# A change to a kernel

A Trainium2 kernel in raw Bass. Each change is traced through the code before it is run; then its result is given, and at the end why.

## The inputs

From the reference program:

~~~python
kernel_name = 'mk_prb_d2_jaxref_r4_18b752'
~~~

The reference program's inputs, by name, type and shape:

~~~text
L0_attn_x: float32 [8, 512, 256]
L0_attn_W_DKV: float32 [256, 64]
L0_attn_W_UK: float32 [64, 256]
L0_attn_W_UV: float32 [64, 256]
L0_attn_W_UQ: float32 [256, 256]
L0_attn_W_O: float32 [256, 256]
L0_ffn_w1_w: float32 [1024, 256]
L0_ffn_w1_s: float32 [1024]
L0_ffn_w2_w: float32 [1024, 256]
L0_ffn_w2_s: float32 [1024]
L0_ffn_h1_w: float32 [1024, 1024]
L0_ffn_h1_s: float32 [1024]
L0_ffn_h2_w: float32 [1024, 1024]
L0_ffn_h2_s: float32 [1024]
L0_ffn_w3_w: float32 [256, 1024]
L0_ffn_w3_s: float32 [256]
L1_attn_Wqkv: float32 [768, 256]
L1_attn_Wout: float32 [256, 256]
L1_attn_Wpos: float32 [16, 4]
L1_attn_coeffs: float32 [4, 101]
L1_ffn_controller: float32 [256, 16, 4]
L1_ffn_f1: float32 [256, 16, 4, 64]
L1_ffn_f2: float32 [16, 4, 64, 256]
L1_ffn_bias: float32 [16, 4, 64]
~~~

## The kernel

This version passes the check below. Parts that the changes do not touch are left out, as marked.

~~~python
from contextlib import ExitStack
import numpy as np
import concourse.bass as bass
from concourse import mybir
F32 = mybir.dt.float32
F32R = mybir.dt.float32r
BF16 = mybir.dt.bfloat16
ALU = mybir.AluOpType
ACT = mybir.ActivationFunctionType
AX_X = mybir.AxisListType.X
P = 128
B, T, D = 8, 512, 256
KD = D // P
TT = T // P
H, HD = 16, 16
PAIRS = H // 2
QUADS = H // 4
HROWS = P // 2
# ... lines 19 to 22 left out
E = NE * ES
# ... lines 24 to 29 left out
UW = 2 * T - P
class Tally:
    def __init__(self, sem, per=0, grant=0, unit=1):
        self.sem, self.per, self.grant, self.unit = sem, per * unit, grant * unit, unit
# ... lines 34 to 61 left out
def clears(sp, tallies):
    numbers = sorted(tally.sem.num for tally in tallies)
    first = 0
    for n in range(1, len(numbers) + 1):
        if n == len(numbers) or numbers[n] != numbers[n - 1] + 1:
            sp.sem_clear(range(numbers[first], numbers[n - 1] + 1))
            first = n
def latent_attention(nc, x_d, out_d, xh_d, xl_d, w, c, sems, front):
    with ExitStack() as ctx:
        def sb(name, shape, dt=F32):
            return ctx.enter_context(nc.sbuf_tensor(f"l0_{name}", shape, dt))
        tallies = []
        def sem(name, per=0, grant=0, unit=1):
            tallies.append(Tally(sems.enter_context(nc.semaphore(f"l0_{name}")), per, grant, unit))
            return tallies[-1]
        STEPS, LAG, RING = 32, 13, 4
# ... lines 78 to 96 left out
        prob = sb("prob", [P, RING, 4, T])
        minus = prob[0:2].rearrange("r u a t -> r (u a) t")[:, 0:PAIRS]
# ... lines 99 to 119 left out
        a_ps, a_max = sem("a_ps", STEPS), sem("a_max", STEPS)
        m_ps, tops_ready = sem("m_ps", QUADS), sem("tops_ready", QUADS)
        b_ps, p_exp, p_done = sem("b_ps", STEPS), sem("p_exp", STEPS), sem("p_done", STEPS)
        value_ps, o_copied, ot_ps = sem("value_ps", QUADS * TT), sem("o_copied", QUADS), sem("ot_ps", 2)
# ... lines 124 to 130 left out
        def later(s):
            return -(s // STEPS), s % STEPS
        placed = [[] for s in range(STEPS)]
# ... lines 134 to 157 left out
        for g in range(QUADS):
            off, s = later(8 * g + 9)
            placed[s].append(("maxima", off, g))
            off, s = later(8 * g + 8 + LAG - STEPS)
            placed[s].append(("stack", off, g))
        for s in range(STEPS):
            STEADY += placed[s]
            STEADY.append(("prob", 0 if s >= LAG else -1, (s - LAG) % STEPS))
            STEADY.append(("score", 0, s))
        LAST_READ = {"score": a_max, "prob": p_exp, "x_turn": xt_full, "v": v_ready, "qk": qk_copied,
                     "heads_turn": mix_ready, "mix_turn": mt_full, "out": out_ready}
        READS = {"heads_turn": 2}
        USES = [e for e in STEADY if e[0] in LAST_READ]
        assert len(USES) % 3 == 0
        def slot(kind, n):
            return slots[[(u[0], u[2]) for u in USES].index((kind, n)) % 3]
# ... lines 174 to 190 left out
        def wait(eng, tally, k, b):
            value = tally.at(k, b)
            if not isinstance(value, int) or value > 0:
                eng.wait_ge(tally.sem, value)
        def hold(eng, held, tally, k, b):
            wait(eng, tally, k, b)
# ... lines 197 to 207 left out
        def load_stack(eng, n, pr):
            src = parts[64 * (n % 2) + 32 * pr:64 * (n % 2) + 32 * pr + 32, n // 2].bitcast(F32)
            for s, (first, step) in enumerate(((1, 1), (0, 2), (1, 2))):
                eng.dma_start(stacks[s:P:4, :, 2 * n + pr].bitcast(F32),
                              src[:, first:first + step + 1:step]).then_inc(stack_in[n][pr].sem, 16)
        def head(a, rows=HROWS):
            return slice(a * HROWS, a * HROWS + rows)
        with nc.Block() as block:
            @block.sync
            def _(sp):
# ... lines 218 to 220 left out
                def emit(kind, b, n, i):
# ... lines 222 to 230 left out
                    if kind == "stack":
                        hold(sp, held_sp, low_ready, n // 2 + 1, b)
                        hold(sp, held_sp, b_ps, 8 * n + 8, b - 1)
# ... lines 234 to 261 left out
            def _(pool):
                def emit(kind, b, n, i):
# ... lines 264 to 279 left out
                    if kind == "prob":
                        g, j, pr, wide, q0 = prob_of(n)
                        hold(pool, held_pool, p_exp, n + 1, b)
                        blk = prob[:, n // 2 % RING, 2 * pr:2 * pr + 2, j * P:(j + 1) * P]
# ... lines 284 to 290 left out
            def _(act):
# ... lines 292 to 302 left out
                act.copy(half_b[:], half[:]).then_inc(half_ready.sem, 1)
# ... lines 304 to 308 left out
                def emit(kind, b, n, i):
                    if kind == "x_copy" and opening(b):
                        wait(act, xt_ps, 1, b)
                        act.copy(xh[:], slot("x_turn", 0)[:]).then_inc(xh_ready.sem, 1)
                    elif kind == "x_copy":
                        wait(act, xt_ps, 1, b)
                        wait(act, xl_ready, 1, b - 1)
                        act.copy(x_full[:], slot("x_turn", 0)[:]).then_inc(xt_full.sem, 1)
                    if kind == "latent_top":
                        wait(act, c_ps, 1, b)
                        act.copy(top[:], m_bank[:]).then_inc(c_top.sem, 1)
                    if kind == "qk_copy" and opening(b):
                        wait(act, qk_ps, n + 1, b)
                        act.copy(parts[:, n, 1:3], slot("qk", n)[:]).then_inc(high_ready.sem, 1)
                    elif kind == "qk_copy":
                        wait(act, qk_ps, n + 1, b)
                        wait(act, low_ready, n, b)
                        act.copy(qk_full[:], slot("qk", n)[:]).then_inc(qk_copied.sem, 1)
# ... lines 327 to 329 left out
                    if kind == "v":
                        wait(act, v_ps, 1, b)
                        wait(act, value_ps, QUADS * TT, b - 1)
                        act.copy(vals[:, :, 0:HD], slot(kind, 0)[:].rearrange("p a (n d) -> p (a n) d", d=HD))\
                           .then_inc(v_ready.sem, 1)
                    if kind == "prob":
                        g, j, pr, wide, q0 = prob_of(n)
                        wait(act, b_ps, n + 1, b)
                        if pr == 0:
                            wait(act, value_ps, n // 2 + 1 - RING, b)
                        act.activation(prob[:, n // 2 % RING, 2 * pr:2 * pr + 2, j * P:T],
                                       slot(kind, n)[:, :, j * P - q0:wide], ACT.Exp).then_inc(p_exp.sem, 1)
# ... lines 342 to 346 left out
                    if kind == "heads_copy":
                        wait(act, value_ps, TT * n + TT, b)
                        wait(act, ot_ps, n // 2, b)
                        act.copy(o_sb[:, n % 2], o_bank[:]).then_inc(o_copied.sem, 1)
                    if kind == "mix_copy" and closing(b):
                        wait(act, mt_ps, 1, b)
                        wait(act, ml_ready, 1, b - 1)
                        act.copy(mixt[:, 0], slot("mix_turn", 0)[:]).then_inc(mh_ready.sem, 1)
                    elif kind == "mix_copy":
                        wait(act, mt_ps, 1, b)
                        wait(act, ml_ready, 1, b - 1)
                        act.copy(mix_full[:], slot("mix_turn", 0)[:]).then_inc(mt_full.sem, 1)
                    if kind == "out":
# ... lines 360 to 363 left out
                        act.copy(out_sb[:].rearrange("p (a t) d -> p a (t d)", a=2), slot(kind, 0)[:])\
                           .then_inc(out_ready.sem, 1)
                    if kind == "store":
                        wait(act, out_ready, 1, b)
                        last = isinstance(b, int) and b == B - 1
                        act.dma_start(out_d[b].rearrange("(t p) d -> p t d", p=P), out_sb[:])\
                           .then_inc(front.attn_saved.sem if last else out_saved.sem, 16)
                turns(act, emit)
            @block.vector
            def _(dve):
# ... lines 374 to 389 left out
                def emit(kind, b, n, i):
# ... lines 391 to 394 left out
                    if kind == "ln_rstd":
# ... lines 396 to 399 left out
                        dve.tensor_scalar(var_eps[:], moments[:, :, 1], EPS, None, ALU.add).then_inc(eps_done.sem, 1)
# ... lines 401 to 406 left out
                    if kind == "x_high" and opening(b):
                        wait(dve, xh_ready, 1, b)
                        dve.tensor_tensor(xl[:], slot("x_turn", 0)[:], xh[:].bitcast(F32), ALU.subtract)\
# ... lines 410 to 416 left out
                    if kind == "latent_low":
# ... lines 418 to 420 left out
                        dve.scalar_tensor_tensor(cs[:], top[:].bitcast(F32), c_low, m_bank[:],
                                                 ALU.mult, ALU.add).then_inc(c_ready.sem, 1)
                    if kind == "qk_high" and opening(b):
                        wait(dve, high_ready, n + 1, b)
                        dve.tensor_tensor(parts[:, n, 0:4:3], slot("qk", n)[:], parts[:, n, 1:3].bitcast(F32),
# ... lines 426 to 436 left out
                    if kind == "mix_high" and closing(b):
                        wait(dve, mh_ready, 1, b)
                        dve.tensor_tensor(mixt[:, 1], slot("mix_turn", 0)[:], mixt[:, 0].bitcast(F32), ALU.subtract)\
# ... lines 440 to 445 left out
                    if kind == "score":
                        g, pr, t, wide = score_of(n)
                        wait(dve, a_ps, n + 1, b)
                        dve.tensor_reduce(peak[:, g, :, pr, t], slot(kind, n)[:, :, 0:(t + 1) * P], AX_X, ALU.max)\
# ... lines 450 to 453 left out
                    if kind == "heads_norm":
                        wait(dve, ot_ps, n + 1, b)
                        src = slot("heads_turn", n)[:].rearrange("p g (t a d) -> p g t a d", t=TT, a=4)
# ... lines 457 to 472 left out
            def _(pe):
                def claim(kind, n, i):
                    names = [(u[0], u[2]) for u in USES]
                    at = names.index((kind, n))
                    for m in range(at - 3, at - len(USES) - 1, -3):
                        before, off, k = USES[m]
                        bb = i + off - (1 if m < 0 else 0)
                        if there(bb):
                            wait(pe, LAST_READ[before], READS.get(before, 1) * (k + 1), bb)
# ... lines 482 to 487 left out
                def emit(kind, b, n, i):
# ... lines 489 to 519 left out
                    if kind == "score":
# ... lines 521 to 531 left out
                        for part in range(2):
                            for a in range(2):
                                r, first = head(a), part * HROWS
                                ins = pe.matmul(out[:, a, t * P + first:(t + 1) * P], half_b[r, part, 0],
                                                half_b[r, part, 1, first:P], start=False, stop=part == 1,
# ... lines 537 to 545 left out
                    if kind == "prob":
# ... lines 547 to 554 left out
                        ins.then_inc(b_ps.sem, 1)
                    if kind == "value":
# ... lines 557 to 564 left out
                        for a in range(4):
                            v0 = (j * H + 4 * g + a) * (HD + 1)
                            ins = pe.matmul(o_bank[32 * a:32 * a + 32, j * P:T], vals_sb[:, v0:v0 + 32],
                                            prob[:, n % RING, a, j * P:T], start=(j == 0), stop=(j == TT - 1),
                                            skip_group_check=True)
                        ins.then_inc(value_ps.sem, 1)
# ... lines 571 to 600 left out
def biased_attention(nc, x_d, out_d, xh_d, xl_d, xn_d, w, c, sems, used, x_stored):
    with ExitStack() as ctx:
        def sb(name, shape, dt=F32):
            return ctx.enter_context(nc.sbuf_tensor(f"l1_{name}", shape, dt))
        tallies = []
        def sem(name, per=0, grant=0, unit=1):
            tallies.append(Tally(sems.enter_context(nc.semaphore(f"l1_{name}")), per, grant, unit))
            return tallies[-1]
        STEPS, LAG, RING, TAKEN = 32, 12, 4, 3
        names = ("q", "k", "v")
        x_in, xn = sb("x_in", [P, TT, D]), sb("xn", [P, TT, D])
        raw_all = sb("raw", [P, 4, KD, D])
        raw = {n: raw_all[:, m] for m, n in enumerate(names + ("o",))}
        wq, wk, wv, wo = (sb(f"w{n}", [P, 2, KD, D], F32R) for n in ("q", "k", "v", "o"))
        mix = sb("mix", [P, TT, D])
        ident, power = sb("ident", [P, P]), sb("power", [P, TT])
        stats, moments = sb("stats", [P, TT, 6]), sb("moments", [P, TT, 2])
        var_eps, rstd, shift = sb("var_eps", [P, TT]), sb("rstd", [P, TT]), sb("shift", [P, TT])
        bias = sb("bias", [P, H, UW])
        out_sb = sb("out_sb", [P, TT, D])
        inv, peak = sb("inv", [P, QUADS, TT, 4]), sb("peak", [P, QUADS, 2, 2, TT])
        sb("spare", [P, 96])
        stacks = sb("stacks", [P, 2, PAIRS, T], F32R)
        xh, xl = sb("xh", [P, KD, T], F32R), sb("xl", [P, KD, T], F32R)
        parts = sb("parts", [P, 2, 4, T], F32R)
        tops = sb("tops", [NE, QUADS, P], F32R)
        vals_sb = sb("vals", [P, TT * H * (HD + 1) + 32])
        vals = vals_sb[:, 0:TT * H * (HD + 1)].rearrange("p (n d) -> p n d", n=TT * H)
        prob = sb("prob", [P, RING, 4, T])
        minus = prob[0:2, 2, 0]
        o_sb = sb("o_sb", [P, 2, T])
        mixt = sb("mixt", [P, 2, KD, T], F32R)
        slots = [ctx.enter_context(nc.psum_tensor(f"l1_slot{j}", [P, 2, T], F32)) for j in range(3)]
        single, o_bank = (ctx.enter_context(nc.psum_tensor(f"l1_{n}", [P, T], F32)) for n in ("single", "o_bank"))
    consts_in, w_in = sem("consts_in", unit=16), {n: sem(f"w_in_{n}", unit=16) for n in names + ("o",)}
    bias_in = [sem(f"bias_in{g}", unit=16) for g in range(QUADS)]
    blank, keyed, ones_ready, w_high, w_ready = \
        sem("blank"), sem("keyed", unit=16), sem("ones_ready"), sem("w_high"), sem("w_ready")
    x_loaded, x_saved = sem("x_loaded", 1, unit=16), sem("x_saved", 2, unit=16)
    xn_saved = sem("xn_saved", 1, unit=16)
    stats_done, moments_done, xn_ready = sem("stats_done", TT), sem("moments_done", TT), sem("xn_ready", TT)
    shift_ready = sem("shift_ready")
    eps_done, rstd_ready = sem("eps_done", 1), sem("rstd_ready", 1)
    xt_ps, xh_ready, xl_ready = sem("xt_ps", KD), sem("xh_ready", KD), sem("xl_ready", KD)
    v_ps, v_ready = sem("v_ps", 2), sem("v_ready", 2)
    qk_ps, high_ready, low_ready = sem("qk_ps", 4), sem("high_ready", 4), sem("low_ready", 4)
    stack_in = [[sem(f"stack_in{g}{pr}", 3, unit=16) for pr in range(2)] for g in range(QUADS)]
    tops_in = [sem(f"tops_in{g}", 2, unit=16) for g in range(QUADS)]
# ... lines 649 to 655 stand in the diff
    out_ps, out_ready = sem("out_ps", TT // 2), sem("out_ready", TT // 2)
    out_saved = sem("out_saved", 1, grant=1, unit=16)
    held_sp, held_dve = sem("held_sp"), sem("held_dve")
    STEADY = []
    def later(s):
        return -(s // STEPS), s % STEPS
    placed = [[] for s in range(STEPS)]
    for g in range(QUADS):
        for j in range(TT):
            off, s = later(8 * g + 2 * j + 4 + TAKEN + LAG)
            placed[s].append(("value", off, TT * g + j))
        placed[s].append(("heads_copy", off, g))
        off, s = later(8 * g + 9)
        placed[s].append(("maxima", off, g))
        off, s = later((29, 30, 41, 44)[g] - STEPS)
        placed[s].append(("stack", off, g))
    for g, s in enumerate((32, 35, 43, 52)):
        off, s = later(s)
        placed[s] += [("heads_turn", off, g), ("heads_norm", off, g)]
    for s, *events in ((0, ("x_load", 1, 0)), (17, ("v", 0, 0)), (18, ("v", 0, 1)),
                       (3, ("ln_stats", 1, 0)), (4, ("ln_stats", 1, 1)), (5, ("ln_stats", 1, 2)),
                       (6, ("ln_stats", 1, 3)), (7, ("ln_rstd", 1, 0)),
                       (12, ("ln", 1, 0)), (13, ("ln", 1, 1)), (14, ("ln", 1, 2)), (15, ("ln", 1, 3)),
                       (18, ("x_turn", 1, 0)), (19, ("x_turn", 1, 1)), (21, ("qk", 1, 0)), (26, ("qk", 1, 1)),
                       (5, ("qk", 0, 2)), (7, ("qk", 0, 3)), (23, ("mix_turn", -1, 0)), (28, ("mix_turn", -1, 1)),
                       (30, ("out", -1, 0)), (31, ("out", -1, 1), ("store", -1, 0))):
        placed[s] += events
    for s in range(STEPS):
        STEADY += placed[s]
        lows = [("qk_low", off, n) for kind, off, n in placed[s] if kind == "qk"]
        STEADY.append(("prob", 0 if s >= LAG else -1, (s - LAG) % STEPS))
        at = s - LAG - TAKEN
        STEADY.append(("prob_exp", 0 if at >= 0 else -1, at % STEPS))
        STEADY.append(("score", 0, s))
        STEADY += lows
    LAST_READ = {"score": a_max, "prob": None, "v": v_ready, "out": out_ready,
                 "maxima": tops_ready, "x_turn": xl_ready, "qk": low_ready, "heads_turn": mix_ready, "mix_turn": ml_ready}
    PAIRED = [e for e in STEADY if e[0] in ("score", "prob") or e[0] == "v" and e[2] == 0]
    PLACE, turn_of = {}, 0
    for kind, off, n in PAIRED:
        PLACE[kind, n], turn_of = turn_of, (turn_of + 1) % 3
        if (kind, n) == ("score", 17):
# ... lines 698 to 711 stand in the diff
        if not opening(b) or n >= 2:
            return single[:]
        return slots[2 if kind == "x_turn" else 0][:, n]
    def there(b):
        return not isinstance(b, int) or 0 <= b < B
    def turns(eng, emit):
        def turn(i):
            for kind, off, n in STEADY:
                if there(i + off):
                    emit(kind, i + off, n, i)
        for i in range(-1, B + 1):
            turn(i)
    def opening(b):
        return isinstance(b, int) and b == 0
    def wait(eng, tally, k, b):
        value = tally.at(k, b)
        if not isinstance(value, int) or value > 0:
            eng.wait_ge(tally.sem, value)
    def hold(eng, held, tally, k, b):
        wait(eng, tally, k, b)
        if not isinstance(b, int):
            eng.sem_inc(held.sem, 1)
    def score_of(n):
        return n // 8, n // 4 % 2, n % 4
    def prob_of(n):
        return n // 8, n // 2 % 4, n % 2
    def shared(b, n):
        return opening(b) and n < 2
    def load_stack(eng, n, pr):
        src = parts[64 * (n % 2) + 32 * pr:64 * (n % 2) + 32 * pr + 32, n // 2].bitcast(F32)
        for s, (first, step) in enumerate(((1, 1), (0, 2), (1, 2))):
            eng.dma_start(stacks[s:P:4, :, 2 * n + pr].bitcast(F32),
                          src[:, first:first + step + 1:step]).then_inc(stack_in[n][pr].sem, 16)
    def head(a, rows=HROWS):
# ... lines 746 to 755 stand in the diff
            sp.dma_start(bias[:, h], rising).then_inc(bias_in[g].sem, 16)
    def open_sp(sp):
        sp.dma_start(x_in[:], x_d[0].rearrange("(t p) d -> p t d", p=P)).then_inc(x_loaded.sem, 16)
        for dst, src in ((power, c["c_pow"]), (ident, c["c_ident"])):
            sp.dma_start(dst[:], src).then_inc(consts_in.sem, 16)
        for name, ap in w["loads"]:
            for dst, src in w["place"](name, raw[name], ap):
                sp.dma_start(dst, src).then_inc(w_in[name].sem, 16)
        sp.dma_start(raw["o"], w["wo"].rearrange("(k p) n -> p k n", p=P)).then_inc(w_in["o"].sem, 16)
        for g in range(QUADS - 1):
            load_bias(sp, g)
    def open_pool(pool):
        pool.wait_ge(consts_in.sem, 16 * 2)
        pool.wait_ge(eps_done.sem, 1)
        pool.tensor_tensor(rstd[:], var_eps[:], power[:], ALU.pow).then_inc(rstd_ready.sem, 1)
        pool.memset(stacks[:, 0].bitcast(F32), 0.0).then_inc(blank.sem, 1)
    def open_act(act):
        for name in names + ("o",):
            act.wait_ge(w_in[name].sem, 16)
            act.activation({"q": wq, "k": wk, "v": wv, "o": wo}[name][:, 0], raw[name], ACT.Copy,
                           scale=HD ** -0.5 if name == "k" else 1.0).then_inc(w_high.sem, 1)
        act.wait_ge(shift_ready.sem, 1)
        for t in range(TT):
            act.activation(xn[:, t], x_in[:, t], ACT.Identity, bias=shift[:, t:t + 1],
                           scale=rstd[:, t:t + 1]).then_inc(xn_ready.sem, 1)
    def open_dve(dve):
        dve.wait_ge(x_loaded.sem, 16)
        for t in range(TT):
            dve.bn_stats(stats[:, t], x_in[:, t]).then_inc(stats_done.sem, 1)
        for t in range(TT):
            dve.wait_ge(stats_done.sem, t + 1)
            dve.bn_aggr(moments[:, t], stats[:, t]).then_inc(moments_done.sem, 1)
        dve.wait_ge(moments_done.sem, TT)
        dve.tensor_scalar(var_eps[:], moments[:, :, 1], EPS, None, ALU.add).then_inc(eps_done.sem, 1)
        dve.wait_ge(rstd_ready.sem, 1)
        dve.scalar_tensor_tensor(shift[:], moments[:, :, 0], -1.0, rstd[:], ALU.mult, ALU.mult)\
           .then_inc(shift_ready.sem, 1)
    def low_weights(dve, first):
        for m, (name, dst) in tuple(enumerate((("q", wq), ("k", wk), ("v", wv), ("o", wo))))[first:first + 2]:
# ... lines 795 to 800 left out
    with nc.Block() as block:
        @block.sync
        def _(sp):
            def emit(kind, b, n, i):
# ... lines 805 to 816 left out
                if kind == "stack":
                    hold(sp, held_sp, low_ready, n // 2 * 2 + 2, b)
                    hold(sp, held_sp, b_ps, 8 * n + 8, b - 1)
                    if n == 0 and isinstance(b, int) and b == 0:
                        sp.wait_ge(keyed.sem, 16)
                    for pr in range(1 if shared(b, n) else 2):
                        load_stack(sp, n, pr)
                if kind == "store" and b != B - 1:
                    wait(sp, out_ready, TT // 2, b)
                    sp.dma_start(out_d[b].rearrange("(t p) d -> p t d", p=P), out_sb[:]).then_inc(out_saved.sem, 16)
                if kind == "maxima":
                    wait(sp, tops_ready, n + 1, b)
                    for a in range(2):
                        row = head(a).stop - 1
                        dst = stacks[row:row + 1, 0, 2 * n:2 * n + 2].rearrange("o r (t c) -> o (r t) c", c=P)
                        sp.dma_start(dst.bitcast(F32), tops[8 * a:8 * a + 8, n].bitcast(F32))\
                          .then_inc(tops_in[n].sem, 16)
            sp.wait_ge(blank.sem, 3)
            sp.dma_start(stacks[HROWS - 1:P:HROWS, 1].bitcast(F32), minus.unsqueeze(1).to_broadcast([2, PAIRS, T])).then_inc(keyed.sem, 16)
            load_bias(sp, QUADS - 1)
            turns(sp, emit)
            sp.wait_ge(x_saved.sem, x_saved.at(2, B - 1))
            sp.wait_ge(xn_saved.sem, xn_saved.at(1, B - 1))
            clears(sp, used)
            sp.wait_ge(v_ready.sem, v_ready.at(1, B - 1))
            for g in range(QUADS):
                for pr in range(2):
                    sp.wait_ge(stack_in[g][pr].sem, stack_in[g][pr].at(3, B - 1))
            next_opening.sp(sp)
        @block.gpsimd
        def _(pool):
            def emit(kind, b, n, i):
                if kind == "ln_rstd" and not opening(b):
                    wait(pool, eps_done, 1, b)
                    nc.gpsimd.tensor_tensor(rstd[:], var_eps[:], power[:], ALU.pow).then_inc(rstd_ready.sem, 1)
                if kind == "ln" and not opening(b):
                    if n == 0:
                        wait(pool, xn_saved, 1, b - 1)
                        wait(pool, xt_ps, KD, b - 1)
# ... lines 856 to 866 stand in the diff
            pool.wait_ge(ones_ready.sem, 1)
            pool.memset(vals[:, :, HD:HD + 1], 1.0).then_inc(ones_ready.sem, 1)
            turns(pool, emit)
        @block.scalar
        def _(act):
            act.sem_inc(out_saved.sem, 16)
            def emit(kind, b, n, i):
                if kind == "x_turn":
                    wait(act, xt_ps, n + 1, b)
                    if n == 0:
                        wait(act, x_saved, 2, b - 1)
                    act.copy(xh[:, n], bank(kind, n, b)).then_inc(xh_ready.sem, 1)
                if kind == "qk":
                    wait(act, qk_ps, n + 1, b)
                    if n % 2 == 0:
                        for g in (n, n + 1):
                            for pr in range(2):
                                wait(act, stack_in[g][pr], 3, b - 1)
                    act.copy(parts[:, n // 2, 1 + n % 2], bank(kind, n, b)).then_inc(high_ready.sem, 1)
                if kind == "v":
                    wait(act, v_ps, n + 1, b)
                    if opening(b):
                        act.wait_ge(ones_ready.sem, 2)
                    wait(act, value_ps, QUADS * TT, b - 1)
                    half = vals[:, TT // 2 * H * n:TT // 2 * H * (n + 1), 0:HD]
                    act.copy(half, slot(kind, 0)[:, n].rearrange("p (n d) -> p n d", d=HD)).then_inc(v_ready.sem, 1)
# ... lines 893 to 903 stand in the diff
                    if n == 0:
                        act.wait_ge(keyed.sem, 16)
                    load_stack(act, n, 1)
                if kind == "heads_copy":
                    wait(act, value_ps, TT * n + TT, b)
                    wait(act, ot_ps, n - 1, b)
                    act.copy(o_sb[:, n % 2], o_bank[:, ::-1]).then_inc(o_copied.sem, 1)
                if kind == "store" and b == B - 1:
                    wait(act, out_ready, TT // 2, b)
                    act.dma_start(out_d[b].rearrange("(t p) d -> p t d", p=P), out_sb[:]).then_inc(out_saved.sem, 16)
                if kind == "mix_turn":
                    wait(act, mt_ps, n + 1, b)
                    act.copy(mixt[:, 0, n], single[:]).then_inc(mh_ready.sem, 1)
                if kind == "out":
                    if n == 0:
                        wait(act, out_saved, 1, b - 1)
                    wait(act, out_ps, n + 1, b)
                    act.copy(out_sb[:, 2 * n:2 * n + 2].rearrange("p t d -> p (t d)"), single[:])\
                       .then_inc(out_ready.sem, 1)
            turns(act, emit)
        @block.vector
        def _(dve):
            def emit(kind, b, n, i):
                if kind in ("ln_stats", "ln_rstd") and opening(b):
                    return
                if kind == "ln_stats":
                    if n == 0:
                        wait(dve, x_loaded, 1, b)
                    dve.bn_stats(stats[:, n], x_in[:, n]).then_inc(stats_done.sem, 1)
                if kind == "ln_rstd":
                    for t in range(TT):
                        hold(dve, held_dve, stats_done, t + 1, b)
                        dve.bn_aggr(moments[:, t], stats[:, t]).then_inc(moments_done.sem, 1)
                    wait(dve, moments_done, TT, b)
                    dve.tensor_scalar(var_eps[:], moments[:, :, 1], EPS, None, ALU.add).then_inc(eps_done.sem, 1)
                if kind == "x_turn":
                    wait(dve, xh_ready, n + 1, b)
                    dve.tensor_tensor(xl[:, n], bank(kind, n, b), xh[:, n].bitcast(F32), ALU.subtract).then_inc(xl_ready.sem, 1)
                    if n == KD - 1 and opening(b):
                        low_weights(dve, 2)
                if kind == "qk_low":
                    wait(dve, high_ready, n + 1, b)
                    dve.tensor_tensor(parts[:, n // 2, n % 2 * 3], bank("qk", n, b), parts[:, n // 2, 1 + n % 2].bitcast(F32),
                                      ALU.subtract).then_inc(low_ready.sem, 1)
                if kind == "mix_turn":
                    wait(dve, mh_ready, n + 1, b)
                    dve.tensor_tensor(mixt[:, 1, n], single[:], mixt[:, 0, n].bitcast(F32), ALU.subtract)\
                       .then_inc(ml_ready.sem, 1)
                if kind == "score":
                    g, pr, t = score_of(n)
                    if n % 8 == 0 and isinstance(b, int) and b == 0:
                        dve.wait_ge(bias_in[g].sem, 16 * 4)
                    hold(dve, held_dve, a_ps, n + 1, b)
                    for a in range(2):
                        src = slot(kind, n)[:, a]
# ... lines 959 to 968 stand in the diff
                if kind == "heads_norm":
                    wait(dve, ot_ps, n + 1, b)
                    src = single[:].rearrange("p (t a d) -> p t a d", t=TT, a=4)
                    dve.reciprocal(inv[:, n], src[:, :, :, HD]).then_inc(inv_ready.sem, 1)
                    wait(dve, inv_ready, n + 1, b)
                    dst = mix[:].rearrange("p t (g a d) -> p t g a d", g=QUADS, a=4)[:, :, n]
                    dve.tensor_tensor(dst, src[:, :, :, 0:HD], inv[:, n].unsqueeze(3).to_broadcast([P, TT, 4, HD]),
                                      ALU.mult).then_inc(mix_ready.sem, 1)
            low_weights(dve, 0)
            turns(dve, emit)
            next_opening.dve(dve)
        @block.tensor
        def _(pe):
            def claim(uses, same, kind, n, i):
                at = [(u[0], u[2]) for u in uses].index((kind, n))
                for m in range(at - 1, at - len(uses) - 1, -1):
                    before, off, k = uses[m]
                    if not same(before, k):
# ... lines 987 to 993 stand in the diff
                return slot(kind, n)
            def claim_single(kind, n, i):
                claim(SINGLE, lambda before, k: True, kind, n, i)
            def product(out, pairs):
                for m, (left, right) in enumerate(pairs):
                    ins = pe.matmul(out, left, right, start=(m == 0), stop=(m == len(pairs) - 1))
                return ins
            def emit(kind, b, n, i):
                if kind == "x_turn":
                    if not opening(b):
                        claim_single(kind, n, i)
                    wait(pe, xn_ready, TT, b)
                    for t in range(TT):
                        ins = pe.transpose(bank(kind, n, b)[:, t * P:(t + 1) * P], xn[:, t, n * P:(n + 1) * P], ident[:])
                    ins.then_inc(xt_ps.sem, 1)
                if kind == "qk":
                    if opening(b):
                        pe.wait_ge(w_ready.sem, 2)
                    if not opening(b) or n >= 2:
                        claim_single(kind, n, i)
                    weight, cut = (wk if n % 2 else wq), slice(n // 2 * P, (n // 2 + 1) * P)
                    wait(pe, xl_ready, KD, b)
                    product(bank(kind, n, b), [(weight[:, p, k, cut], (xl if q else xh)[:, k]) for k in range(KD)
                                        for p, q in PARTS]).then_inc(qk_ps.sem, 1)
                if kind == "v":
                    if opening(b):
                        pe.wait_ge(w_ready.sem, 3)
                    out = claim_pair(kind, 0, i) if n == 0 else slot(kind, 0)
                    for t in range(2 * n, 2 * n + 2):
                        ins = product(out[:, n, (t % 2) * D:(t % 2 + 1) * D],
                                      [((xl if q else xh)[:, k, t * P:(t + 1) * P], wv[:, p, k])
                                       for k in range(KD) for p, q in PARTS])
                    ins.then_inc(v_ps.sem, 1)
                if kind == "score":
                    g, pr, t = score_of(n)
                    if n == 0 and opening(b):
                        wait(pe, low_ready, 2, b)
# ... lines 1031 to 1043 left out
                if kind == "prob":
# ... lines 1045 to 1052 left out
                    ins.then_inc(b_ps.sem, 1)
                if kind == "value":
# ... lines 1055 to 1062 left out
                    for a in range(4):
                        v0 = (j * H + 4 * g + a) * (HD + 1)
                        ins = pe.matmul(o_bank[32 * a:32 * a + 32, :], vals_sb[:, v0:v0 + 32],
                                        prob[:, n % RING, a], start=(j == 0), stop=(j == TT - 1),
                                        skip_group_check=True)
                    ins.then_inc(value_ps.sem, 1)
# ... lines 1069 to 1104 left out
        for dst, src in zip((self.wpos, self.coeffs), self.sources):
# ... lines 1106 to 1126 left out
class Layers:
    NAMES = ("w1", "w2", "h1", "h2", "w3")
    def __init__(self, nc, ctx, tag, low_too):
        self.low_too, self.tallies = low_too, []
        def sem(name, per=0, grant=0, unit=1):
            self.tallies.append(Tally(ctx.enter_context(nc.semaphore(f"{tag}_{name}")), per, grant, unit))
            return self.tallies[-1]
        self.sem = sem
# ... lines 1135 to 1138 left out
        self.scaled, self.added, self.out_done = sem("scaled", 2), sem("added", 1), sem("out_done", 2)
# ... lines 1140 to 1144 left out
    def pool_batch(self, pool, i, t):
        for n in range(3 * KH):
            layer, o = n // KH, n % KH
            if n == 2 * KH:
                pool.wait_ge(self.x_in_s.sem, self.x_in_s.at(2, i))
                pool.tensor_tensor(t.x_in[:], t.x_in[:], t.attn[:], ALU.add).then_inc(self.added.sem, 1)
# ... lines 1151 to 1173 left out
    def dve_batch(self, dve, i, t, beside, rows_ahead=None):
        for n in range(3 * KH):
            layer, o = n // KH, n % KH
            if layer == 0:
                dve.wait_ge(self.t_done.sem, self.t_done.at(o + 1, i))
                dve.scalar_tensor_tensor(t.gated[:, o % 2], t.tanh[:, o % 2], 1.0, t.gates[o % 3][:],
                                         ALU.add, ALU.mult).then_inc(self.half_gated.sem, 1)
# ... lines 1181 to 1192 left out
        for m in range(2):
# ... lines 1194 to 1197 left out
            dve.wait_ge(self.added.sem, self.added.at(1, i))
            dve.wait_ge(self.scaled.sem, self.scaled.at(m + 1, i))
            dve.tensor_tensor(dst, t.x_in[:, 2 * m:2 * m + 2], dst, ALU.add).then_inc(self.out_done.sem, 1)
    def pe_batch(self, pe, i, t, parts_there, beside=None):
        def products(outs_, pairs, first, last):
            for k in range(len(pairs[0])):
                for out, ps in zip(outs_, pairs):
                    ins = pe.matmul(out, *ps[k], start=first and k == 0, stop=last and k == len(ps) - 1,
# ... lines 1206 to 1225 left out
        def part(n, ks, src, done, first, last):
            layer, o = n // KH, n % KH
            m, cut = ("h1", "h2")[layer], slice(o * P, (o + 1) * P)
            for k in ks:
# ... lines 1230 to 1232 left out
                ins = pe.matmul(t.hidden[n % 4][:], t.hi[m][:, k, cut], src[layer % 2][:, k], start=first and k == 0,
                                stop=last and k == KH - 1, skip_group_check=True)
# ... lines 1235 to 1279 left out
        def out_low_part(b):
            if self.low_too:
                cut = slice(b * P, (b + 1) * P)
                pe.wait_ge(self.lo_in[0].sem, self.lo_in[0].at(2 * KH + 1, i))
                last = products([t.outs[b // 2][:, (b % 2) * D:(b % 2 + 1) * D]],
                                [[(t.hh[0][:, k, cut], t.low_w3[:, k]) for k in range(KH)]], False, False)
                if b == TT - 1:
                    last.then_inc(self.lo_used.sem, 1)
# ... lines 1288 to 1301 left out
class Front:
# ... lines 1303 to 1308 left out
    def __init__(self, nc, ctx, sems, x_d, attn_d, xh_d, xl_d, out_d, w, c, lo_d, bias):
        def sb(name, shape, dt=F32):
            return ctx.enter_context(nc.sbuf_tensor(f"f_{name}", shape, dt))
# ... lines 1312 to 1345 left out
        for dst, src in ((self.ident, self.ident_d), (t.gate_s, w["w1_s"]), (t.both_s, w["w2_s"]), (t.h1_s, w["h1_s"]),
                         (t.h2_s, w["h2_s"])):
# ... lines 1348 to 1355 left out
def layers(nc, x_d, attn_d, xh_d, xl_d, out_d, w, c, lo_d, bias, front, used):
    with ExitStack() as ctx:
        def sb(name, shape, dt=F32):
            return ctx.enter_context(nc.sbuf_tensor(f"f_{name}", shape, dt))
# ... lines 1360 to 1386 left out
        table = BiasTable(nc, sb, f.sem, *bias, c, [psum[6], psum[6], psum[7]],
# ... lines 1388 to 1411 left out
    def slot(tiles, n, m):
        return tiles[n % 2][:].rearrange("p a b -> p (a b)")[:, 0:wide[m]]
# ... lines 1414 to 1421 left out
    def again_sp(sp):
        for n, (m, k) in enumerate(chunks):
            if n >= 2:
                sp.wait_ge(lo_made.sem, n - 1)
            sp.dma_start(slot(lo_raw, n, m), w[m + "_w"][k * P:(k + 1) * P]).then_inc(raw_in[n % 2].sem, 16)
# ... lines 1427 to 1448 left out
    def again_act(act):
        for n, (m, k) in enumerate(chunks):
            act.wait_ge(lo_made.sem, n + 1)
            act.dma_start(lo_d[m][k * P:(k + 1) * P], slot(lo, n, m)).then_inc(saved[n % 2].sem, 16)
        with act.Fori(0, B) as i:
            g.act_batch(act, i, t, nothing)
    def again_dve(dve):
        dve.sem_inc(g.lo_used.sem, 1)
        dve.sem_inc(g.out_saved.sem, 16)
        for n, (m, k) in enumerate(chunks):
# ... lines 1459 to 1461 left out
            dve.tensor_tensor(slot(lo, n, m), slot(lo_raw, n, m), t.hi[m][:, k].bitcast(F32), ALU.subtract)\
# ... lines 1463 to 1646 left out
def choose(nc, sel, xh_d, xl_d, xn_d, pt_d, controller, c, first):
    with ExitStack() as ctx:
        def sb(name, shape, dt=F32):
            return ctx.enter_context(nc.sbuf_tensor(f"s_{name}", shape, dt))
        tallies = []
        def sem(name, per=0, grant=0, unit=1):
            tallies.append(Tally(ctx.enter_context(nc.semaphore(f"s_{name}")), per, grant, unit))
            return tallies[-1]
# ... lines 1655 to 1679 left out
        def wait(eng, tally, k, b):
            value = tally.at(k, b)
            if not isinstance(value, int) or value > 0:
                eng.wait_ge(tally.sem, value)
        def slot_wait(eng, tally, k, b, s):
            if isinstance(b, int):
                if tally.at(k, b // 2) > 0:
                    eng.wait_ge(tally.sem, tally.at(k, b // 2))
            else:
                eng.wait_ge(tally.sem, b * (tally.per // 2) + (tally.at(k) - s * (tally.per // 2)))
# ... lines 1690 to 1715 left out
        with nc.Block() as block:
            @block.sync
            def _(sp):
# ... lines 1719 to 1723 left out
                def rows(b, s):
                    if isinstance(b, int) and b == 1:
                        first.load(sp)
# ... lines 1727 to 1767 left out
            def _(dve):
                dve.wait_ge(consts_in.sem, 16 * 4)
                def ahead(b, s):
# ... lines 1771 to 1773 left out
                    dve.tensor_tensor(logits[:], lg_bank[:], tie[:], ALU.add).then_inc(lg_ready.sem, 1)
# ... lines 1775 to 1794 left out
                first.spread(dve)
# ... lines 1796 to 1830 left out
def tile_of(pair):
    step = P // NE // 2
    first = pair // step * E * 2 * step + pair % step
    return slice(first, first + (E * 2 - 1) * step + 1, step)
class Turns:
    R, TURNS = 2, E // 4
    def __init__(self, nc, ctx, f1, f2, bias):
        def sb(name, shape):
            return ctx.enter_context(nc.sbuf_tensor(f"e_{name}", shape, F32))
        def sem(name, per=0, unit=1):
            return Tally(ctx.enter_context(nc.semaphore(f"e_{name}")), per, 0, unit)
        self.f1, self.f2, self.bias = f1, f2, bias
        self.bias_raw, self.bias_sb = sb("bias_raw", [P, E]), sb("bias", [P, E // 2])
# ... lines 1844 to 1846 left out
    def more(self, nc, ctx):
        for n, tiles, shape in (("w1", self.w1, [P, KD, self.R * P]), ("w2", self.w2, [P, self.R, D])):
            tiles.append(ctx.enter_context(nc.sbuf_tensor(f"e_{n}_1", shape, F32)))
# ... lines 1850 to 1857 left out
    def load(self, sp):
        for a in range(2):
            sp.dma_start(self.bias_raw[a * ESZ:(a + 1) * ESZ, :], self.bias).then_inc(self.bias_in.sem, 16)
# ... lines 1861 to 1868 left out
def apply(nc, sel, first, pt_d, x_d, attn_d, out_d, c):
    with ExitStack() as ctx:
        def sb(name, shape, dt=F32):
            return ctx.enter_context(nc.sbuf_tensor(f"e_{name}", shape, dt))
        def sem(name, per=0, unit=1):
            return Tally(ctx.enter_context(nc.semaphore(f"e_{name}")), per, 0, unit)
        first.more(nc, ctx)
        R, TURNS, C = first.R, first.TURNS, 4
        UNITS, TILES = R * TURNS, B * TT
        w1, w2 = first.w1, first.w2
# ... lines 1879 to 1889 left out
        added, turned, rows_ready = sem("added"), [sem("turned0"), sem("turned1")], [sem("rows0"), sem("rows1")]
        sum_ps, summed = sem("sum_ps"), sem("summed")
        def wait(eng, tally, n):
            if n > 0:
                eng.wait_ge(tally.sem, n)
# ... lines 1895 to 1906 left out
        with nc.Block() as block:
            @block.sync
            def _(sp):
# ... lines 1910 to 1915 left out
                for m in range(1, TURNS):
                    wait(sp, in_ps, R * (m - 1))
                    first.load_w1(sp, m)
                    wait(sp, out_ps, R * (m - 1))
                    first.load_w2(sp, m)
# ... lines 1921 to 1930 left out
            def _(pool):
                for b in range(B):
                    wait(pool, sums_in[b % 2], 32 * (b // 2 + 1))
                    pool.tensor_tensor(x_in[:, b % 2], x_in[:, b % 2], attn[:, b % 2], ALU.add).then_inc(added.sem, 1)
            @block.scalar
            def _(act):
                def hidden(v):
                    wait(act, in_ps, v + 1)
                    wait(act, out_ps, v - 1)
                    act.activation(inner[:, v % 2], in_banks[v % 2][:, 0:GROUPS], ACT.Relu,
                                   bias=first.bias_sb[:, v:v + 1]).then_inc(inner_ready.sem, 1)
# ... lines 1942 to 1944 left out
                act.wait_ge(first.bias_ready.sem, 2)
# ... lines 1946 to 1951 left out
            def _(dve):
# ... lines 1953 to 1959 left out
                def add(u):
                    b, t = u // TT, u % TT
                    if t == 0:
                        wait(dve, saved[b % 2], 16 * (b // 2))
                        wait(dve, added, b + 1)
                    wait(dve, sum_ps, u + 1)
                    dve.tensor_tensor(out_sb[:, b % 2, t], sum_banks[u % 2][:, 0:D], x_in[:, b % 2, t], ALU.add)\
                       .then_inc(summed.sem, 1)
                fetch(0)
                for u in range(TILES):
                    if u + 1 < TILES:
                        fetch(u + 1)
                    add(u)
            @block.tensor
            def _(pe):
                def hidden(v):
                    m, j = v // R, v % R
                    if j == 0:
                        wait(pe, first.w1_in[m % 2], 16 * (m // 2 + 1))
# ... lines 1979 to 1985 left out
                def output(v):
                    m, j = v // R, v % R
                    if j == 0:
                        wait(pe, first.w2_in[m % 2], 16 * (m // 2 + 1))
# ... lines 1990 to 2034 left out
def ffn(nc, x_d, attn_d, xh_d, xl_d, out_d, w, c, lo_d, bias):
    LATER.append((x_d, attn_d, xh_d, xl_d, out_d, w, c, lo_d, bias))
def select(nc, sel, xh_d, xl_d, xn_d, pt_d, controller, c):
    LATER.append((xh_d, xl_d, xn_d, pt_d, controller, c))
def experts(nc, sel, inter_d, f1, f2, bias, c):
    LATER.append((f1, f2, bias))
def combine(nc, inter_d, pt_d, x_d, attn_d, out_d):
# ... lines 2042 to 2053 left out
    with ExitStack() as ctx:
        sel = ctx.enter_context(nc.sbuf_tensor("chosen", [P, KD, E, GROUPS], F32))
        first = Turns(nc, ctx, *weights)
        choice = choose(nc, sel, *chosen, first)
        second_pass.send(next(choice))
        next(choice)
        apply(nc, sel, first, pt_d, x_d, attn_d, out_d, chosen[-1])
# ... lines 2061 to 2071 left out
        return nc.dram_tensor(name, shape, dt, kind=SCRATCH).ap()
# ... lines 2073 to 2119 left out
~~~

## The check

Each version is built for the chip and then run in the instruction-level simulator with its race detector on. The run must end, and the outputs must be finite and agree with the reference within bounds. A version can fail by a data race, a semaphore race, a deadlock, NaN or inf, wrong values, a read of memory that it has not written, or a refusal by the build. The simulator fills memory that was never written with NaN and refuses most reads of bytes that still belong to an earlier tile. The race detector takes semaphore waits and drains, with what follows from them, as order. Queue order serves between TensorE's matmuls and transposes, except in the row-tile case below; on another engine it does not order a compute instruction's write after an earlier compute instruction's read, whatever the distance. It also counts as data races, when nothing orders them, two engines on one PSUM bank and 32-partition quadrant, reads included; two matmuls from different row tiles of one tiling mode into one bank and quadrant; and two Pool instructions in which different Q7 cores both read or both write the same 16 partitions, the cores being counted from each operand's start partition. A wait on an engine's compute instruction covers its earlier compute instructions. Most reads of SBUF or PSUM bytes last written under another tensor's name are refused, padding included.

## Change 1, to the kernel above

~~~diff
--- before.py
+++ after.py
@@ -649,7 +649,7 @@
     a_ps, a_max = sem("a_ps", STEPS), sem("a_max", STEPS)
     m_ps, tops_ready = sem("m_ps", QUADS), sem("tops_ready", QUADS)
     b_ps, p_exp = sem("b_ps", STEPS), sem("p_exp", STEPS)
-    p_copied, p_pooled, p_added = sem("p_copied", STEPS * 3 // 4), sem("p_pooled", STEPS * 3 // 4), sem("p_added", STEPS // 4)
+    p_copied, p_pooled, p_added = sem("p_copied", STEPS), sem("p_pooled", STEPS), sem("p_added", STEPS // 2)
     value_ps, o_copied, ot_ps = sem("value_ps", QUADS * TT), sem("o_copied", QUADS), sem("ot_ps", QUADS)
     inv_ready, mix_ready = sem("inv_ready", QUADS), sem("mix_ready", QUADS)
     mt_ps, mh_ready, ml_ready = sem("mt_ps", KD), sem("mh_ready", KD), sem("ml_ready", KD)
@@ -698,14 +698,12 @@
             turn_of = (turn_of + 1) % 3
     SINGLE = [e for e in STEADY if e[0] in ("maxima", "x_turn", "qk", "heads_turn", "mix_turn", "out")]
     assert turn_of == 0
-    def pooled(n):
-        return n % 4 != 1
-    def added(n):
-        return (p_pooled, n // 4 * 3 + (0, 0, 1, 2)[n % 4] + 1) if pooled(n) else (p_added, n // 4 + 1)
+    def heads_by_pool(n):
+        return 1 if n % 2 else 2
     def released(kind, k):
         if kind == "prob":
-            return (p_copied, added(k)[1]) if pooled(k) else added(k)
-        return LAST_READ[kind], 2 if kind == "v" else k + 1
+            return [(p_copied, k + 1)] + ([(p_added, k // 2 + 1)] if heads_by_pool(k) == 1 else [])
+        return [(LAST_READ[kind], 2 if kind == "v" else k + 1)]
     def slot(kind, n):
         return slots[PLACE[kind, n]]
     def bank(kind, n, b):
@@ -746,10 +744,11 @@
         return slice(a * HROWS, a * HROWS + rows)
     def probs(n):
         return prob[:, n // 2 % RING, 2 * (n % 2):2 * (n % 2) + 2]
-    def add_bias(eng, n, src):
+    def add_bias(eng, n, src, first, last):
         g, j, pr = prob_of(n)
         h = 4 * g + 2 * pr
-        return eng.tensor_tensor(probs(n), src, bias[:, h:h + 2, j * P:j * P + T], ALU.add)
+        return eng.tensor_tensor(probs(n)[:, first:last], src[:, first:last],
+                                 bias[:, h + first:h + last, j * P:j * P + T], ALU.add)
     def load_bias(sp, g):
         for h in range(4 * g, 4 * g + 4):
             rising = bass.AP(w["ext"].tensor, w["ext"].offset + h * 2 * T, [[1, P], [1, UW]])
@@ -856,11 +855,11 @@
                         wait(pool, rstd_ready, 1, b)
                     pool.tensor_scalar(xn[:, n], x_in[:, n], moments[:, n, 0:1], rstd[:, n:n + 1],
                                        ALU.subtract, ALU.mult).then_inc(xn_ready.sem, 1)
-                if kind == "prob" and pooled(n):
+                if kind == "prob":
                     if n % 8 == 0 and opening(b):
                         pool.wait_ge(bias_in[n // 8].sem, 16 * 4)
-                    wait(pool, p_copied, added(n)[1], b)
-                    add_bias(pool, n, probs(n)).then_inc(p_pooled.sem, 1)
+                    wait(pool, p_copied, n + 1, b)
+                    add_bias(pool, n, probs(n), 0, heads_by_pool(n)).then_inc(p_pooled.sem, 1)
             pool.memset(minus, -1.0).then_inc(blank.sem, 1)
             pool.memset(stacks[:, 1].bitcast(F32), 0.0).then_inc(blank.sem, 1)
             pool.memset(vals_sb[:], 0.0).then_inc(ones_ready.sem, 1)
@@ -893,11 +892,13 @@
                 if kind == "prob":
                     if n % 2 == 0:
                         wait(act, value_ps, n // 2 + 1 - RING, b)
-                    if pooled(n):
-                        wait(act, b_ps, n + 1, b)
-                        act.copy(probs(n), slot(kind, n)[:]).then_inc(p_copied.sem, 1)
+                    wait(act, b_ps, n + 1, b)
+                    some = heads_by_pool(n)
+                    act.copy(probs(n)[:, 0:some], slot(kind, n)[:, 0:some]).then_inc(p_copied.sem, 1)
                 if kind == "prob_exp":
-                    wait(act, *added(n), b)
+                    wait(act, p_pooled, n + 1, b)
+                    if heads_by_pool(n) == 1:
+                        wait(act, p_added, n // 2 + 1, b)
                     act.activation(probs(n), probs(n), ACT.Exp).then_inc(p_exp.sem, 1)
                 if kind == "stack" and shared(b, n):
                     wait(act, low_ready, n // 2 * 2 + 2, b)
@@ -959,10 +960,10 @@
                         ins = dve.tensor_tensor_reduce(src, src, bias[:, 4 * g + 2 * pr + a, t * P:t * P + T], 1.0,
                                                        3 * NEG, ALU.add, ALU.max, peak[:, g, a, pr, t:t + 1])
                     ins.then_inc(a_max.sem, 1)
-                if kind == "prob" and not pooled(n):
+                if kind == "prob" and heads_by_pool(n) == 1:
                     wait(dve, value_ps, n // 2 + 1 - RING, b)
                     wait(dve, b_ps, n + 1, b)
-                    add_bias(dve, n, slot(kind, n)[:]).then_inc(p_added.sem, 1)
+                    add_bias(dve, n, slot(kind, n), 1, 2).then_inc(p_added.sem, 1)
                 if kind == "maxima":
                     wait(dve, m_ps, n + 1, b)
                     dve.tensor_copy(tops[:, n], single[0:NE, 0:P]).then_inc(tops_ready.sem, 1)
@@ -987,7 +988,8 @@
                         continue
                     bb = i + off - (1 if m < 0 else 0)
                     if there(bb):
-                        wait(pe, *released(before, k), bb)
+                        for tally, count in released(before, k):
+                            wait(pe, tally, count, bb)
                         break
             def claim_pair(kind, n, i):
                 claim(PAIRED, lambda before, k: PLACE[before, k] == PLACE[kind, n], kind, n, i)
~~~

### Trace

1. The diff in order.
- Tallies: `p_copied` and `p_pooled` become `STEPS` (32) per batch, `p_added` becomes `STEPS // 2` (16).
- `pooled`/`added` give way to `heads_by_pool(n)`: 1 for odd n, 2 for even n. `released` now returns a list of pairs.
- `add_bias` takes a head range `first:last` on `probs(n)`, `src` and `bias`.
- Pool runs for every prob n, on heads `0:heads_by_pool(n)`.
- ACT copies heads `0:some` of every slot. `prob_exp` waits on `p_pooled`, and on `p_added` for odd n.
- DVE adds head 1 for odd n, straight from PSUM.
- PE `claim` loops over the list.

2. Do the per-batch totals match the increments? ACT's `then_inc(p_copied.sem, 1)` stands outside any parity test, so it adds 32 a batch. Pool's `p_pooled` also adds 32. DVE's `p_added` comes under `heads_by_pool(n) == 1`, so n = 1, 3, ..., 31, or 16. All three agree with the tallies. The waits for odd n use `n // 2 + 1`: n=1 gives 1, n=3 gives 2, n=17 gives 9, n=31 gives 16, which is exactly the ordinal of DVE's increment. `p_pooled` at `n + 1` is likewise exact. Each semaphore has one incrementing engine, so no two sources can meet one wait. The highest value is 8 x 32 = 256, as `a_max` already reaches.

3. Do ACT and DVE meet in one PSUM bank on an odd n? `slots` are `[P, 2, T]` F32; T = 512 gives 2048 bytes, one bank per head, and three such slots plus `single` and `o_bank` fill the 8 banks. ACT reads `slot(kind, n)[:, 0:1]`, bank 0 of the pair. DVE reads `src[:, 1:2]`, bank 1. The Trainium skill's PSUM page makes the collision a matter of bank and quadrant, so concurrent reads in two different banks are clean. For even n DVE does not touch the slot at all. Both engines first pass `b_ps` at `n + 1`, after the PE's last matmul into it.

4. Can the PE overwrite the slot before both readers end? For odd k `released` gives `[(p_copied, k + 1), (p_added, k // 2 + 1)]`, for even k only `p_copied`, whose copy then covers both heads. `claim` does `for tally, count in released(before, k): wait(pe, tally, count, bb)`, and the `break` sits beside the `for`, under `if there(bb)`; both waits are emitted and the outer search stops. The non-prob return is a one-item list, so `SINGLE` claims and `v` (count 2) unpack the same way. `LAST_READ["prob"]` is None but that branch is not reached for prob. The score that DVE then writes in place in the slot stands behind the PE's matmul, hence behind ACT's read.

5. SBUF writes to `prob`. Take n=9: `probs(9)` is `prob[:, 0, 2:4]`. ACT writes head 2, DVE head 3; disjoint bytes. The previous tenant is n=1, read by value index 0. DVE waits `value_ps` at 9//2 + 1 - 4 = 1; that is value 0 done, and value 0 itself needs the exps of n=0 and 1. ACT waits the same count at n=8 under `if n % 2 == 0`, and n=9 follows on the ACT queue, so the wait already held. In batch 1, n=1 asks 0 + 1 - 4 = -3 relative to batch 1, the 13th value of batch 0, index 12: ring 12 % 4 = 0, the right one. At n=31 the count is 12, value index 11, ring 3, which is where 31//2 % 4 = 3 lands. In batch 0, counts at or below zero make no wait, and no tenant exists then.

6. Does Pool's in-place add have an order before and after? It waits `p_copied` at `n + 1`, so ACT's copy of its heads has completed. For odd n it touches `[:, 0:1]` only, never DVE's head. The exp reads and rewrites both heads behind `wait(act, p_pooled, n + 1, b)` and `wait(act, p_added, n // 2 + 1, b)`. Each byte the exp reads is therefore covered: even n by Pool alone, odd n by Pool plus DVE. All operands begin at partition 0, so successive Pool instructions keep each core on its own 16 partitions.

7. `minus = prob[0:2, 2, 0]` overlaps n=4's head 0. Could ACT's copy overrun the keyed DMA that reads it? Stack 0 is placed with `later(29 - 32)`, off 1, step 29, so batch 0's comes in turn i = -1. There ACT, for the shared stack, does `act.wait_ge(keyed.sem, 16)`. The copy for n=4 comes in turn 0, step 16. The order is set. DVE's n=5 takes ring 2, head 3, outside `minus`.

8. Bias data: has DVE waited for it? The score branch waits `bias_in[g]` at n = 8g, step 8g; prob 8g+1 is at step 8g+13, later on the same queue. Pool waits at `n % 8 == 0`. The group's g = n//8, j = n//2 % 4, pr = n % 2. For n=31: h = 14, DVE reads head 15, columns 384 to 896, and `UW` = 896. Head 15 is the last of 16; in bounds.

9. Operand rules. Pool sees only SBUF (`probs(n)` and `bias`). DVE's add has one PSUM input and one SBUF input, fp32, into SBUF. Shapes are `[P, 1, T]` on all three operands for a single head and `[P, 2, T]` for two. DVE passes `slot(kind, n)` without `[:]`; the sliced form `slot(kind, n)[:, a]` is used in the score branch, so slicing it inside `add_bias` works. No new allocation appears.

10. Is there a cycle, now that DVE serves n = 3, 7, ... too and ACT also serves n = 1, 5, ...? In a step the order is placed events, prob, `prob_exp`, score, then any `qk_low`. PE's prob n at step n+12 mostly follows score n+10 in its slot, needing `a_max` from DVE two steps earlier. PE's score n+13 mostly follows prob n, needing, for odd n, `p_added` from step n+12, which DVE reaches before score n+13. DVE's prob needs only `b_ps` from the same step and `value_ps`; value index m is at step 2m+19, so prob n=9 (step 21) needs value 0 (step 19). That value needs exp 1, at step 16, which needs Pool's and DVE's prob 1 at step 13. All point backwards. `v` joins the same rotation, and its claim waits on an earlier use.

Are Pool's `ln` waits a trap? They ask for `xn_saved` and `xt_ps` of batch b-1, or `rstd_ready`, fed from step 7; none needs a later prob.

11. Values: bias is added once per head. Even n: Pool for 0 and 1. Odd n: Pool for 0, DVE for 1. No head is added twice, and exp follows. The same-queue neighbours of DVE's new adds are `heads_norm`, `maxima` and score, none of which writes `probs(n)` head 1.

12. PE's own prob and value bodies are partly left out; the diff does not alter them, and the printed waits agree with their indices. Nothing found leads to a failure. The riskiest new access is DVE reading bank 1 of an odd slot while ACT reads bank 0, with the slot's reuse afterwards; it is closed by `return [(p_copied, k + 1)] + ([(p_added, k // 2 + 1)] if heads_by_pool(k) == 1 else [])`. The forecast is that the version passes.

Verdict before the run: it passes the check (chance of passing: 92 in 100).

### Result

The version passed the check. It also gave the right result on a Trainium2 chip.

## Why change 1 passed

A near version failed with a data race:

~~~text
PsumBankConflict: PSUM bank conflict (core 0): Activation READ(l1_slot0) and the earlier DVE READ(l1_slot0) both use PSUM bank 0, partitions 0-31, and nothing orders them: the earlier instruction is DVE instruction #1110 and engine Activation is only synchronized with DVE instructions through #1105.
Prior Instruction I-10804 : DVE TensorTensor wait:S[l1_b_ps]>=1 out=[dt.float32@l1_prob_set+384:[[8192, 128], [512, 2], [1, 128]]] in=[dt.float32@l1_slot0_set+384:[[1024, 128], [512, 2], [1, 128]], dt.float32@l1_bias_set+384:[[14336, 128], [896, 2], [1, 128]]] op=AluOpType.add  update:S[l1_p_added]++1
[cut]
~~~

From that version to this one (the hunks that bear on the fault; 2 others are left out):

~~~diff
--- before.py
+++ after.py
@@ -699,8 +699,9 @@
     SINGLE = [e for e in STEADY if e[0] in ("maxima", "x_turn", "qk", "heads_turn", "mix_turn", "out")]
     assert turn_of == 0
-    CUT = T - P
+    def heads_by_pool(n):
+        return 1 if n % 2 else 2
     def released(kind, k):
         if kind == "prob":
-            return [(p_copied, k + 1), (p_added, k + 1)]
+            return [(p_copied, k + 1)] + ([(p_added, k // 2 + 1)] if heads_by_pool(k) == 1 else [])
         return [(LAST_READ[kind], 2 if kind == "v" else k + 1)]
     def slot(kind, n):
@@ -747,6 +748,6 @@
         g, j, pr = prob_of(n)
         h = 4 * g + 2 * pr
-        return eng.tensor_tensor(probs(n)[:, :, first:last], src[:, :, first:last],
-                                 bias[:, h:h + 2, j * P + first:j * P + last], ALU.add)
+        return eng.tensor_tensor(probs(n)[:, first:last], src[:, first:last],
+                                 bias[:, h + first:h + last, j * P:j * P + T], ALU.add)
     def load_bias(sp, g):
         for h in range(4 * g, 4 * g + 4):
@@ -893,8 +894,10 @@
                         wait(act, value_ps, n // 2 + 1 - RING, b)
                     wait(act, b_ps, n + 1, b)
-                    act.copy(probs(n)[:, :, 0:CUT], slot(kind, n)[:, :, 0:CUT]).then_inc(p_copied.sem, 1)
+                    some = heads_by_pool(n)
+                    act.copy(probs(n)[:, 0:some], slot(kind, n)[:, 0:some]).then_inc(p_copied.sem, 1)
                 if kind == "prob_exp":
                     wait(act, p_pooled, n + 1, b)
-                    wait(act, p_added, n + 1, b)
+                    if heads_by_pool(n) == 1:
+                        wait(act, p_added, n // 2 + 1, b)
                     act.activation(probs(n), probs(n), ACT.Exp).then_inc(p_exp.sem, 1)
                 if kind == "stack" and shared(b, n):
@@ -958,9 +961,8 @@
                                                        3 * NEG, ALU.add, ALU.max, peak[:, g, a, pr, t:t + 1])
                     ins.then_inc(a_max.sem, 1)
-                if kind == "prob":
-                    if n % 2 == 0:
-                        wait(dve, value_ps, n // 2 + 1 - RING, b)
+                if kind == "prob" and heads_by_pool(n) == 1:
+                    wait(dve, value_ps, n // 2 + 1 - RING, b)
                     wait(dve, b_ps, n + 1, b)
-                    add_bias(dve, n, slot(kind, n), CUT, T).then_inc(p_added.sem, 1)
+                    add_bias(dve, n, slot(kind, n), 1, 2).then_inc(p_added.sem, 1)
                 if kind == "maxima":
                     wait(dve, m_ps, n + 1, b)
~~~

The likeliest break was ACT and DVE reading one odd prob slot at once: on the slot both wait for `b_ps` at `n + 1` (DVE also waits for `value_ps`, for `prob`), and nothing orders them with each other. By the PSUM skill page, exclusion goes by bank and 32-partition quadrant, not by column, and reads against reads count; the message agrees. Each slot is `[P, 2, T]` F32, and 512 × 4 = 2048 bytes makes each head one bank. For odd n, `slot(kind, n)[:, 0:some]` gives ACT bank 0 of the pair, and `add_bias(dve, n, slot(kind, n), 1, 2)` gives DVE the other.

The near version cut by column: `CUT = T - P` is 384, ACT copied `[:, :, 0:CUT]` and DVE added `CUT, T`, each over both heads. The message shows DVE reading `l1_slot0_set+384` with `[512, 2], [1, 128]`, columns 384 to 511 of both heads, after `l1_b_ps` reached 1. The ACT instruction is not printed; it is likely the copy of columns 0 to 383. The columns are disjoint, yet both are in bank 0.

Reuse of the slot is held by `released`, which makes the PE wait for `p_copied`, and for `p_added` on odd n. Before the change one engine evacuated a whole slot, so this pair did not arise.

The trace in hindsight. The forecast was right, and step 3 decided it: 2048 bytes per head, ACT in one bank of the slot and DVE in the other. Step 4 closed the slot's reuse.

Step 11 is false where it says "The same-queue neighbours of DVE's new adds are `heads_norm`, `maxima` and score". At step 19 DVE runs `x_turn` 1 immediately before prob 7, and `ln_stats` 0 and `ln_rstd` come at steps 3 and 7, with probs 23 and 27. None of these writes `prob`, so the close survives.

Step 5's claim that value 0 needs the exps of n=0 and 1 rests on left-out PE lines. The pass leaves no failure from that doubt or from step 10's order in the checker.

To carry over. When evacuation of a PSUM tile is split between two engines with no order between them, check that the cut falls on a bank (or quadrant) boundary: disjoint columns of one bank still collide, even when both engines only read.
